# A change to a kernel

A Trainium2 kernel in Tile. Each change is traced through the code before it is run; then its result is given, and at the end why.

## The inputs

The reference program's inputs, by name, type and shape:

~~~text
L0_attn_x: float32 [16, 256, 256]
L0_attn_nu_log: float32 [32]
L0_attn_theta_log: float32 [32]
L0_attn_B_re: float32 [32, 256]
L0_attn_B_im: float32 [32, 256]
L0_attn_C_re: float32 [256, 32]
L0_attn_C_im: float32 [256, 32]
L0_attn_D: float32 [256]
L0_ffn_proj1: float32 [1024, 256]
L0_ffn_proj1_bias: float32 [1024]
L0_ffn_proj2: float32 [256, 1024]
L0_ffn_proj2_bias: float32 [256]
L0_ffn_gate_w: float32 [256, 8]
L1_attn_Wq: float32 [256, 3072]
L1_attn_Wkv_a: float32 [256, 128]
L1_attn_kv_norm_w: float32 [64]
L1_attn_Wkv_b: float32 [64, 4096]
L1_attn_Wo: float32 [2048, 256]
L1_ffn_base_w: float32 [256, 256]
L1_ffn_base_b: float32 [256]
L1_ffn_router_w: float32 [8, 256]
L1_ffn_router_b: float32 [8]
L1_ffn_lora_A: float32 [8, 256, 16]
L1_ffn_lora_B: float32 [8, 16, 256]
~~~

## The kernel

This version passes the check below. Parts that the changes do not touch are left out, as marked.

~~~python
import math
from contextlib import ExitStack
import numpy as np
import concourse.bass as bass
import concourse.tile as tile
from concourse import mybir
from concourse.masks import make_causal_mask, make_identity
from concourse._compat import with_exitstack
F32 = mybir.dt.float32
I32 = mybir.dt.int32
AF = mybir.ActivationFunctionType
ALU = mybir.AluOpType
AX = mybir.AxisListType
PSUM = bass.MemoryType.PSUM
P = 128
B, S, D = 16, 256, 256
NTOK = B * S
CH = 512
NCH = NTOK // CH
TPC = CH // P
NST = 32
FF = 1024
NFC = FF // P
NH = 16
NPAIR = NH // 2
NOPE, ROPE, VD, KVL = 128, 64, 128, 64
# ... lines 27 to 35 left out
def tile_two_layers(ctx: ExitStack, tc: tile.TileContext, d: dict, out: bass.AP):
    nc = tc.nc
    class InOrder:
        def __init__(self, engine):
            self.engine, self.last = engine, None
# ... lines 41 to 54 left out
    class Later:
        def __init__(self):
            self.todo, self.done, self.marks = [], 0, {}
        def mark(self, name):
            self.marks[name] = self.done + len(self.todo)
        def on(self, engine):
            later = self
            class Engine:
                def __getattr__(self, name):
                    return lambda *args, **kw: later.todo.append(
                        lambda: getattr(engine, name)(*args, **kw)
                    )
            return Engine()
        def write(self, n=None):
            if isinstance(n, str):
                n = self.marks[n] - self.done
            n = len(self.todo) if n is None else n
            for f in self.todo[:n]:
                f()
            del self.todo[:n]
            self.done += n
    pe = InOrder(nc.tensor)
    const = ctx.enter_context(tc.tile_pool(name="const", bufs=1))
    xpool = ctx.enter_context(tc.tile_pool(name="xres", bufs=1))
    w1 = ctx.enter_context(tc.tile_pool(name="w1", bufs=1))
    x_dram = d["x"].rearrange("b s d -> (b s) d")
    out_dram = out.rearrange("b s d -> (b s) d")
    X = []
    for ch in range(NCH):
        xt = xpool.tile([P, TPC, D], F32, tag=f"x{ch}", name=f"x{ch}")
        X.append(xt)
    def load_x(ch, e=nc.sync):
# ... lines 87 to 89 left out
    ident = const.tile([P, P], F32, tag="ident", name="ident")
# ... lines 91 to 101 left out
    wlat = w1.tile([P, 2, NH, KVL], F32, tag="wlat", name="wlat")
    wrope = w1.tile([P, 2, NH // 4, 2, 4, HR], F32, tag="wrope", name="wrope")
    wkva = w1.tile([P, 2, P], F32, tag="wkva", name="wkva")
    wout = w1.tile([P, NPAIR, D], F32, tag="wout", name="wout")
# ... lines 106 to 108 left out
    bb_bc = w1.tile([P, D], F32, tag="bb_bc", name="bb_bc")
# ... lines 110 to 134 left out
    def layer_norm(pool, src, dst, tag, v=nc.vector, g=nc.gpsimd, between=None):
        st = pool.tile([P, TPC, 6], F32, tag="ln_st", name=f"st_{tag}")
        mv = pool.tile([P, TPC, 2], F32, tag="ln_mv", name=f"mv_{tag}")
        ve = pool.tile([P, TPC], F32, tag="ln_ve", name=f"ve_{tag}")
# ... lines 139 to 152 left out
    def transpose_rows(psum, ptag, src, dst, tag, a=nc.scalar, v=nc.vector):
        for c in range(2):
            ps = psum.tile([P, CH], F32, tag=ptag, name=f"tp_{tag}_{c}")
# ... lines 156 to 163 left out
    def bc(ap, n):
        return ap.unsqueeze(1).to_broadcast([ap.shape[0], n, ap.shape[1]])
# ... lines 166 to 168 left out
    x1 = ctx.enter_context(tc.tile_pool(name="x1", bufs=2))
    ak = ctx.enter_context(tc.tile_pool(name="ak1", bufs=2))
    qm = ctx.enter_context(tc.tile_pool(name="qm1", bufs=2))
    qr = ctx.enter_context(tc.tile_pool(name="qr1", bufs=1))
    qp = ctx.enter_context(tc.tile_pool(name="q1", bufs=2))
    sp = InOrder(nc.sync)
    ve = InOrder(nc.vector)
    ac = InOrder(nc.scalar)
    gp = InOrder(nc.gpsimd)
    place = {}
    def m1(name, shape):
        return place["pool"].tile(shape, F32, tag=place["tag"], name=name)
# ... lines 181 to 185 left out
    def norm_begin(ch):
        k = chunks[ch]
        st = sm1.tile([P, TPC, 6], F32, tag="ln_st", name=f"st_1_{ch}")
        k.mv = sm1.tile([P, TPC, 2], F32, tag="ln_mv", name=f"mv_1_{ch}")
        v = sm1.tile([P, TPC], F32, tag="ln_ve", name=f"ve_1_{ch}")
        k.rs = sm1.tile([P, TPC], F32, tag="ln_rs", name=f"rs_1_{ch}")
        for j in range(TPC):
            ve.bn_stats(st[:, j, :], X[ch][:, j, :])
        for j in range(TPC):
            ve.bn_aggr(k.mv[:, j, :], st[:, j, :])
        ve.tensor_scalar(v, k.mv[:, :, 1], LN_EPS, None, ALU.add)
        gp.tensor_tensor(k.rs, v, mhalf, ALU.pow)
    def norm_end(ch):
        k = chunks[ch]
        k.xn = x1.tile([P, TPC, D], F32, tag="xn", name=f"xn1_{ch}", bufs=1)
        for j in range(TPC):
            ve.tensor_scalar(
                k.xn[:, j, :], X[ch][:, j, :], k.mv[:, j, 0:1], k.rs[:, j : j + 1],
                ALU.subtract, ALU.mult,
            )
    def transpose_chunk(ch):
        k = chunks[ch]
        k.xnT = x1.tile([P, 2, CH], F32, tag="xnT", name=f"xnT1_{ch}")
        for c in range(2):
            ps = m1(f"tp_1_{ch}_{c}", [P, CH])
            for j in range(TPC):
                pe.transpose(ps[:, j * P : (j + 1) * P], k.xn[:, j, c * P : (c + 1) * P], ident)
            ac.copy(k.xnT[:, c, :], ps)
    def kv_begin(ch):
        k = chunks[ch]
        k.pkv = pkv = m1(f"pkv_{ch}", [P, TPC, P])
        for j in range(TPC):
            for c in range(2):
                pe.matmul(
                    pkv[:, j, :], k.xnT[:, c, j * P : (j + 1) * P], wkva[:, c, :],
                    start=(c == 0), stop=(c == 1),
                )
        k.row = ak.tile([P, TPC, P], F32, tag="row", name=f"row_{ch}")
        k.tmp = tmp = ak.tile([P, 3, TPC, KVL], F32, tag="tmp", name=f"tmp_{ch}", bufs=1)
        sq, ra, rb = tmp[:, 0], tmp[:, 1], tmp[:, 2]
        ss = sm1.tile([P, TPC], F32, tag="ss", name=f"ss_{ch}")
        k.rk = sm1.tile([P, TPC], F32, tag="rk", name=f"rk_{ch}")
        ac.activation(sq, pkv[:, :, 0:KVL], AF.Square)
        x1_ = pkv[:, :, KVL : KVL + HR]
        x2_ = pkv[:, :, KVL + HR : P]
        ve.tensor_tensor(ra[:, :, 0:HR], x1_, rope_k[:, 0], ALU.mult)
        ve.tensor_tensor(ra[:, :, HR:ROPE], x2_, rope_k[:, 0], ALU.mult)
        ve.tensor_tensor(rb[:, :, 0:HR], x2_, rope_k[:, 1], ALU.mult)
        ve.tensor_tensor(rb[:, :, HR:ROPE], x1_, rope_k[:, 2], ALU.mult)
        ve.tensor_reduce(ss, sq, AX.X, ALU.add)
        ve.tensor_scalar(ss, ss, 1.0 / KVL, RMS_EPS, ALU.mult, ALU.add)
        gp.tensor_tensor(k.rk, ss, mhalf, ALU.pow)
        gp.tensor_tensor(k.row[:, :, KVL:P], ra, rb, ALU.add)
    def kv_end(ch):
        k = chunks[ch]
        sq = k.tmp[:, 0]
        ve.tensor_tensor(sq, k.pkv[:, :, 0:KVL], bc_in(k.rk, KVL), ALU.mult)
        ve.tensor_tensor(k.row[:, :, 0:KVL], sq, bc(kvw_bc, TPC), ALU.mult)
    def key_chunk(ch):
        k = chunks[ch]
        pk = m1(f"pk_{ch}", [P, CH])
        for j in range(TPC):
            pe.transpose(pk[:, j * P : (j + 1) * P], k.row[:, j, :], ident)
        k.kT = ak.tile([P, CH], F32, tag="kT", name=f"kT_{ch}")
        ac.copy(k.kT, pk)
    def router_chunk(ch):
        k = chunks[ch]
        lg = sm1.tile([P, TPC, NE], F32, tag="lg", name=f"lg_{ch}")
        mid = ak.tile([P, TPC, P], F32, tag="tmp", name=f"mid_{ch}", bufs=1)
        for jp in range(2):
# ... lines 256 to 267 left out
        def t3(name):
# ... lines 269 to 271 left out
        def first_max(l, n, between=None):
# ... lines 273 to 285 left out
        _, oh1 = first_max(lg, 1, exps)
        l2 = t3("l2")
        ve.scalar_tensor_tensor(l2, oh1, -3e38, lg, ALU.mult, ALU.add)
        _, oh2 = first_max(l2, 2)
# ... lines 290 to 300 left out
    G = 4
# ... lines 302 to 306 left out
    groups = [Group() for _ in range(NCH * NG)]
    def query_mm(n, t):
        q = groups[n]
        ch, g = divmod(n, NG)
        k = chunks[ch]
        if t == 0:
            q.qg = qp.tile([P, CH // 32, G, 32], F32, tag="qg", name=f"qg_{n}")
            q.rot = qr.tile([P, 2, CH], F32, tag="qrot", name=f"qrot_{n}")
            q.mul, q.ps = [None, None], [None] * 4
        q.ps[t] = ps = m1(f"pq_{n}_{t}", [P, CH])
        for c in range(2):
            if t < 2:
                w = wrope[:, c, g, t, :, :].rearrange("p h f -> p (h f)")
            else:
                h0 = g * G + 2 * (t - 2)
                w = wlat[:, c, h0 : h0 + 2, :]
            pe.matmul(ps, w, k.xnT[:, c, :], start=(c == 0), stop=(c == 1))
    def query_mul(n, t):
        q = groups[n]
        q.mul[t] = m = qm.tile([P, 2, CH], F32, tag="qmul", name=f"qmul_{n}_{t}")
        for r in range(2):
            ve.tensor_tensor(
                m[:, r, :].rearrange("p (b s) -> p b s", b=2),
                q.ps[t].rearrange("p (b s) -> p b s", b=2),
                bc(rot_q[:, r, :], 2), ALU.mult,
            )
    def query_lat(n, t):
        q = groups[n]
        for hh in range(2):
            ac.mul(
                q.qg[0:64, :, 2 * (t - 2) + hh, :],
                q.ps[t][64 * hh : 64 * hh + 64, :].rearrange("p (a q) -> p a q", q=32), SCALE,
            )
    def query_rot(n):
        q = groups[n]
        m0, m1_ = q.mul
        gp.tensor_tensor(q.rot[:, 0, :], m0[:, 0, :], m1_[:, 1, :], ALU.subtract)
        gp.tensor_tensor(q.rot[:, 1, :], m1_[:, 0, :], m0[:, 1, :], ALU.add)
    def query_move(n):
        q = groups[n]
        for r in range(2):
            for h in range(G):
                sp.dma_start(
                    q.qg[64 + 32 * r : 96 + 32 * r, :, h, :],
                    q.rot[32 * h : 32 * h + 32, r, :].rearrange("p (a q) -> p a q", q=32),
                )
    with ExitStack() as l0:
        w0 = l0.enter_context(tc.tile_pool(name="w0", bufs=1))
# ... lines 355 to 363 stand in the diff
        b1 = w0.tile([P, NFC], F32, tag="b1", name="b1")
        b2_bc = w0.tile([P, D], F32, tag="b2_bc", name="b2_bc")
        d_bc = w0.tile([P, D], F32, tag="d_bc", name="d_bc")
        bst = w0.tile([2 * NST, D], F32, tag="bst", name="bst")
        cst = w0.tile([P, D], F32, tag="cst", name="cst")
        sgn = w0.tile([P, 3], F32, tag="sgn", name="sgn")
        par = w0.tile([P, 2], F32, tag="par", name="par")
        p1d = d["proj1T"].rearrange("(c p) f -> p c f", p=P)
        p2d = d["proj2T"].rearrange("(c p) f -> p c f", p=P)
        s0 = InOrder(nc.sync)
        a0 = InOrder(nc.scalar)
        def load_p1(e, f0, f1):
            e.dma_start(p1T[:, :, f0:f1], p1d[:, :, f0:f1])
        load_p1(a0, 0, FF // 4)
        a0.dma_start(b1, d["proj1_b"])
        a0.dma_start(par, d["par"])
        load_p1(a0, FF // 4, FF // 2)
        for j in range(TPC):
            s0.dma_start(X[0][:, j, :], x_dram[j * P : (j + 1) * P, :])
        load_p1(s0, FF // 2, FF)
        a0.dma_start(sgn, d["signs"])
        s0.dma_start(bst, d["B_stack"][0 : 2 * NST, :])
        load_x(1, s0)
        for z in range(2):
            s0.dma_start(p2T[:, 4 * z : 4 * z + 4, :], p2d[:, 4 * z : 4 * z + 4, :])
        s0.dma_start(b2_bc, d["proj2_b"].partition_broadcast(P))
        s0.dma_start(d_bc, d["D"].partition_broadcast(P))
        s0.dma_start(cst, d["C_stack"][0])
        for ch in range(2, NCH):
            load_x(ch)
        load_layer1(wraw)
        def norm0(ch, between=None):
            xn = a2.tile([P, TPC, D], F32, tag="xn", name=f"xn0_{ch}")
            layer_norm(sm, X[ch], xn, f"0_{ch}", v0, g0, between)
            return xn
        def turn0(ch, xn):
            xnT = a2.tile([P, 2, CH], F32, tag="xnT", name=f"xnT0_{ch}")
            if ch == 1:
                transpose_rows(ps_mm, "mm", xn, xnT, f"0_{ch}", a0, v0)
            else:
                transpose_rows(ps_mm, "mm", xn, xnT, f"0_{ch}")
            return xnT
        v0 = InOrder(nc.vector)
        later = Later()
        g0 = InOrder(nc.gpsimd)
        pv, pa, pg = later.on(v0), later.on(a0), later.on(g0)
        def exp_of(x, n, tag):
            t = [w0.tile([P, n], F32, tag=f"e{tag}{i}", name=f"e{tag}{i}") for i in range(5)]
# ... lines 412 to 430 left out
        def tiny(name, n=1):
            return w0.tile([P, n], F32, tag=name, name=name)
# ... lines 433 to 441 left out
        prev = th
        for part in parts:
            pv.scalar_tensor_tensor(rr, k2, -part, prev, ALU.mult, ALU.add)
            prev = rr
# ... lines 446 to 453 left out
        pa.activation(chf, ab, AF.Sin, bias=halfpi, scale=-0.5)
# ... lines 455 to 472 left out
        def unit(k):
            c, s = rot[:, k, 0:1], rot[:, k, 1:2]
            pv.tensor_tensor(u, c, c, ALU.mult)
            pv.scalar_tensor_tensor(f, s, s, u, ALU.mult, ALU.add)
            pv.tensor_scalar(f, f, -0.5, 1.5, ALU.mult, ALU.add)
            pv.tensor_scalar(rot[:, k, :], rot[:, k, :], f, None, ALU.mult)
        pv.tensor_tensor(u, sh, sh, ALU.mult)
        pv.tensor_scalar(rot[:, 0, 0:1], u, -2.0, 1.0, ALU.mult, ALU.add)
        pv.tensor_scalar(rot[:, 0, 1:2], sh, chf, 2.0, ALU.mult, ALU.mult)
        unit(0)
        for k in range(1, 8):
            c, s = rot[:, k - 1, 0:1], rot[:, k - 1, 1:2]
            pv.tensor_tensor(u, s, s, ALU.mult)
            pv.scalar_tensor_tensor(rot[:, k, 0:1], c, c, u, ALU.mult, ALU.subtract)
            pv.tensor_scalar(rot[:, k, 1:2], s, c, 2.0, ALU.mult, ALU.mult)
            unit(k)
        ct = w0.tile([P, S], F32, tag="ct", name="ct")
        stb = w0.tile([P, S], F32, tag="stb", name="stb")
        dtmp = w0.tile([P, 2, S // 2], F32, tag="dtmp", name="dtmp")
        pv.memset(ct[:, 0:1], 1.0)
        pv.memset(stb[:, 0:1], 0.0)
        for k in range(8):
            n = 1 << k
            c, s = rot[:, k, 0:1], rot[:, k, 1:2]
            pv.tensor_scalar(dtmp[:, 0, :n], stb[:, :n], s, None, ALU.mult)
            pv.tensor_scalar(dtmp[:, 1, :n], ct[:, :n], s, None, ALU.mult)
            pv.scalar_tensor_tensor(
                ct[:, n : 2 * n], ct[:, :n], c, dtmp[:, 0, :n], ALU.mult, ALU.subtract
            )
            pv.scalar_tensor_tensor(
                stb[:, n : 2 * n], stb[:, :n], c, dtmp[:, 1, :n], ALU.mult, ALU.add
            )
        sns = w0.tile([P, S], F32, tag="sns", name="sns")
        pv.tensor_scalar(sns, stb, sgn[:, 1:2], -1.0, ALU.mult, ALU.mult)
        decay = w0.tile([P, S], F32, tag="decay", name="decay")
        pv.memset(decay, 1.0)
        pv.tensor_scalar(decay, decay, mag, None, ALU.mult)
        pv.memset(decay[:, 0:1], 0.0)
        def turn_b():
            psb = ps_mm.tile([P, 2, 2 * NST], F32, tag="mm", name="psb")
            for c in range(2):
                pe.transpose(
                    psb[:, c, :], bsc[:, c * P : (c + 1) * P], ident[0 : 2 * NST, 0 : 2 * NST]
                )
            a0.copy(bT, psb)
# ... lines 518 to 524 stand in the diff
            wqn, wo, wkb, wvb = big[:, 0], big[:, 1], small[:, 0], small[:, 1]
            nc.sync.dma_start(wqn, d["wq_nopeT"][hs].rearrange("h p e -> p h e"))
            nc.sync.dma_start(wkb, d["wkb_T"][:, hs, :])
            nc.sync.dma_start(wvb, d["wvb_T"][:, hs, :])
# ... lines 529 to 555 stand in the diff
                        ph, p1T[:, c, fc * P : (fc + 1) * P], xnT[:, c, :],
# ... lines 557 to 565 stand in the diff
            for b in range(2):
                for r in range(2):
                    i, o = 64 * b + 32 * (1 - r), 64 * b + 32 * r
# ... lines 569 to 615 stand in the diff
            for j2 in range(2):
                for b in range(2):
                    rows = slice(64 * b, 64 * b + 64)
                    pe.matmul(
                        py[b][:, j2, :], h[rows, j2 * P : (j2 + 1) * P], csc[rows, :],
# ... lines 621 to 631 stand in the diff
            st = sm.tile([P, TPC, 6], F32, tag="ln_st", name="st_0_0")
            mv = sm.tile([P, TPC, 2], F32, tag="ln_mv", name="mv_0_0")
            ve = sm.tile([P, TPC], F32, tag="ln_ve", name="ve_0_0")
            rs = sm.tile([P, TPC], F32, tag="ln_rs", name="rs_0_0")
            hT = [hpool.tile([P, CH], F32, tag="hT", name=f"hT_0_{fc}") for fc in range(NFC)]
            X0 = X[0]
            def warm():
                ps = ps_mm.tile([P, CH], F32, tag="mm", name="warm")
                for z in range(NWARM):
                    pe.matmul(ps[:, 0:P], ident, ident, start=True, stop=True)
            def stats(js):
                for j in js:
                    v0.bn_stats(st[:, j, :], X0[:, j, :])
                    v0.bn_aggr(mv[:, j, :], st[:, j, :])
                if js[-1] % 2:
                    z = slice(js[-1] - 1, js[-1] + 1)
                    v0.tensor_scalar(ve[:, z], mv[:, z, 1], LN_EPS, None, ALU.add)
                    g0.tensor_tensor(rs[:, z], ve[:, z], mhalf[:, z], ALU.pow)
            def apply(js):
                for j in js:
                    v0.tensor_scalar(
                        xn[:, j, :], X0[:, j, :], mv[:, j, 0:1], rs[:, j : j + 1],
                        ALU.subtract, ALU.mult,
                    )
            def turn(js):
                ps = ps_mm.tile([P, 2, 2 * P], F32, tag="mm", name=f"tp_0_0_{js[0]}")
                for c in range(2):
                    for j2, j in enumerate(js):
                        pe.transpose(
                            ps[:, c, j2 * P : (j2 + 1) * P], xn[:, j, c * P : (c + 1) * P], ident
                        )
                return ps
            def keep(js, ps):
                v0.tensor_copy(xnT[:, :, js[0] * P : (js[1] + 1) * P], ps)
            def hide(js, f0, f1):
                z = slice(js[0] * P, (js[1] + 1) * P)
                for fc in range(f0, f1):
                    ph = ps_mm.tile([P, 2 * P], F32, tag="mm", name=f"ph_0_{fc}_{js[0]}")
                    for c in range(2):
                        pe.matmul(
                            ph, p1T[:, c, fc * P : (fc + 1) * P], xnT[:, c, z],
                            start=(c == 0), stop=(c == 1),
                        )
                    a0.activation(hT[fc][:, z], ph, AF.Gelu, bias=b1[:, fc : fc + 1])
            warm()
            stats((0, 1))
            later.write(4)
            apply((0, 1))
            ps = turn((0, 1))
            stats((2,))
            keep((0, 1), ps)
            stats((3,))
            later.write(3)
            apply((2, 3))
            hide((0, 1), 0, 4)
            ps = turn((2, 3))
            later.write("exp")
            keep((2, 3), ps)
            hide((0, 1), 4, NFC)
            hide((2, 3), 0, NFC)
            xn2 = norm0(1, lambda: later.write("angle"))
            later.write("gain")
            xnT2 = turn0(1, xn2)
            later.write()
# ... lines 696 to 780 stand in the diff
    ps_sc = ctx.enter_context(tc.tile_pool(name="ps_sc", bufs=3, space=PSUM))
    a2 = ctx.enter_context(tc.tile_pool(name="a1", bufs=2))
    pp = ctx.enter_context(tc.tile_pool(name="p1", bufs=2))
    fix = ctx.enter_context(tc.tile_pool(name="fix1", bufs=1))
    dp = ctx.enter_context(tc.tile_pool(name="far1", bufs=3, space=bass.MemoryType.DRAM))
    def mid_chunk(ch):
        k = chunks[ch]
        pmT = m1(f"pmT_{ch}", [P, CH])
        for j in range(TPC):
            pe.transpose(pmT[:, j * P : (j + 1) * P], k.mg[:, j, :], ident)
        k.mT = a2.tile([P, CH], F32, tag="mT", name=f"mT_{ch}", bufs=1)
        ac.copy(k.mT, pmT)
    def gate_begin(ch, jp):
        k = chunks[ch]
        if jp == 0:
            k.g2 = a2.tile([P, TPC, D], F32, tag="g2", name=f"g2_{ch}")
        pg = m1(f"pg_{ch}_{jp}", [P, 2, D])
        for j2 in range(2):
            cols = slice((2 * jp + j2) * P, (2 * jp + j2 + 1) * P)
            for c in range(2):
                pe.matmul(
                    pg[:, j2, :], k.xnT[:, c, cols], wbase[:, c, :],
                    start=(c == 0), stop=False,
                )
            pe.matmul(pg[:, j2, :], k.mT[:, cols], wlb, start=False, stop=True)
        k.h = a2.tile([P, 2, D], F32, tag="h", name=f"h_{ch}_{jp}", bufs=1)
        ve.scalar_tensor_tensor(k.h, pg, 0.5, bc(bb_bc, 2), ALU.mult, ALU.add)
        ac.activation(k.g2[:, 2 * jp : 2 * jp + 2, :], k.h, AF.Tanh)
    def gate_end(ch, jp):
        k = chunks[ch]
        g = k.g2[:, 2 * jp : 2 * jp + 2, :]
        ve.scalar_tensor_tensor(g, g, 1.0, k.h, ALU.add, ALU.mult)
    PACK = (((7, 0), (6, 256)), ((5, 0), (4, 192), (3, 384)), ((2, 0), (1, 96), (0, 192)))
    WID = [P if a < 4 else S for a in range(NQ)]
    OFF = [sum(WID[:a]) for a in range(NQ)]
    nc.gpsimd.memset(kmask, 0.0)
    for h in range(G):
        nc.gpsimd.affine_select(
            out=kmask[32 * h : 32 * h + 32, :], in_=kmask[32 * h : 32 * h + 32, :],
            compare_op=ALU.is_ge, fill=-BIG, base=0, pattern=[[-1, 32]], channel_multiplier=1,
        )
    NPR = 2
    prs = [fix.tile([P, sum(WID)], F32, tag=f"pr{n}", name=f"pr{n}") for n in range(NPR)]
    for t in prs:
# ... lines 825 to 828 left out
    class Unit:
        def __init__(self, i):
            self.i = i
            self.ch, r = divmod(i, 2 * NG)
            self.g, self.b = divmod(r, 2)
            self.n = f"{self.ch}_{self.g}_{self.b}"
            self.pr = prs[i % NPR]
    def score_pack(u, pi):
# ... lines 837 to 860 left out
        for a, o in pack:
            w = 32 * (a + 1)
            ac.activation(
                u.pr[:, OFF[a] : OFF[a] + w], sc[:, o : o + w], AF.Exp,
                bias=u.nm[:, a : a + 1], accum_out=u.sr[:, a : a + 1],
# ... lines 866 to 873 left out
    THIRDS = ((0, 0), (4, 0), (4, 4))
    def turn(u, z):
        if z == 1:
            u.turned = pp.tile([P, 4, 3, P], F32, tag="turned", name=f"turned_{u.n}", bufs=2)
        a0, k0 = THIRDS[z]
# ... lines 879 to 897 left out
    def turn_here(u, z):
        if z == 1:
            new_pT(u)
        a0, k0 = THIRDS[z]
# ... lines 902 to 910 left out
    def values(u, e=None):
# ... lines 912 to 925 left out
        if b == 0:
            k.attT.append(a2.tile([P, 2, CH], F32, tag="attT", name=f"attT_{u.n}", bufs=6))
# ... lines 928 to 940 left out
    def finish_out(ch, j, last=False):
        k = chunks[ch]
        tag, bufs = (("o", 2), ("o", 2), ("h", 1), ("tmp", 1))[j if last else 0]
# ... lines 944 to 950 left out
    FINISH = (3, 4, 5, 7)
    units = [Unit(i) for i in range(LAST)]
    for i in range(LAST):
        ch, r = divmod(i, PER)
# ... lines 955 to 959 left out
        more = ch + 1 < NCH
        last = ch - 1 if ch and r in FINISH else None
# ... lines 962 to 1022 left out
    ch = NCH - 1
# ... lines 1024 to 1036 left out
        finish_out(ch, j, last=True)
def _layout(v):
# ... lines 1039 to 1054 left out
    r1, r2 = deint(wq[:, :, NOPE:])
# ... lines 1056 to 1080 left out
    one = np.ones((KVL, S), f4)
# ... lines 1082 to 1103 left out
~~~

## The check

Each version is built for the chip and then run in the instruction-level simulator with its race detector on. The run must end, and the outputs must be finite and agree with the reference within bounds. A version can fail by a data race, a semaphore race, a deadlock, NaN or inf, wrong values, a read of memory that it has not written, or a refusal by the build. The simulator fills memory that was never written with NaN and refuses most reads of bytes that still belong to an earlier tile. Tile gives a tile its slot at its first write; tiles of one tag take their slots in the order in which the code first writes them, while other ready work may be reordered; a deadlock over slots is found when the kernel is built.

## Change 1, to the kernel above

~~~diff
--- before.py
+++ after.py
@@ -355,9 +355,18 @@
         sm = l0.enter_context(tc.tile_pool(name="sm0", bufs=3))
         a2 = l0.enter_context(tc.tile_pool(name="a0", bufs=2))
         hpool = l0.enter_context(tc.tile_pool(name="h0", bufs=10))
-        ps_mm = l0.enter_context(tc.tile_pool(name="ps_mm", bufs=4, space=PSUM))
-        ps_y = l0.enter_context(tc.tile_pool(name="ps_y", bufs=2, space=PSUM))
-        ps_f = l0.enter_context(tc.tile_pool(name="ps_f", bufs=2, space=PSUM))
+        banks = l0.enter_context(tc.tile_pool(name="ps0", bufs=1, space=PSUM))
+        class Ring:
+            def __init__(self, *names):
+                self.names, self.n = names, 0
+            def tile(self, shape, dtype, tag, name):
+                self.n += 1
+                return banks.tile(
+                    shape, dtype, tag=self.names[(self.n - 1) % len(self.names)], name=name
+                )
+        ps_mm = Ring("r1", "r2", "r3", "x")
+        ps_y = Ring("f2", "f3")
+        ps_f = Ring("f0", "f1")
         wraw = [qm.tile([P, NH, ROPE], F32, tag="qmul", name=f"wraw{c}") for c in range(2)]
         p1T = w0.tile([P, 2, FF], F32, tag="p1T", name="p1T")
         p2T = w0.tile([P, NFC, D], F32, tag="p2T", name="p2T")
@@ -518,7 +527,8 @@
         csc = w0.tile([P, D], F32, tag="csc", name="csc")
         pv.tensor_scalar(csc, cst, sgn[:, 1:2], None, ALU.mult)
         HG = 4
-        def fold_heads(g):
+        folds = {}
+        def fold_load(g):
             hs = slice(g * HG, (g + 1) * HG)
             big = qp.tile([P, 2, HG, D], F32, tag="qg", name=f"wqn_wo{g}")
             small = qm.tile([P, 2, HG, KVL], F32, tag="qmul", name=f"wkb_wvb{g}")
@@ -529,27 +539,34 @@
             nc.sync.dma_start(
                 wo, d["Wo"][g * HG * P : (g + 1) * HG * P, :].rearrange("(h p) e -> p h e", p=P)
             )
-            psq = ps_mm.tile([P, 2, HG // 2, 2, KVL], F32, tag="mm", name=f"psq{g}")
+            folds[g] = wqn, wo, wkb, wvb
+        def fold_keys(g, ring, v):
+            wqn, wo, wkb, wvb = folds[g]
+            hs = slice(g * HG, (g + 1) * HG)
+            psq = ring.tile([P, 2, HG // 2, 2, KVL], F32, tag="mm", name=f"psq{g}")
             for h in range(HG):
                 for c in range(2):
                     pe.matmul(
                         psq[:, c, h // 2, h % 2, :], wqn[:, h, c * P : (c + 1) * P],
                         wkb[:, h, :], start=True, stop=True,
                     )
+            v.tensor_copy(wlat[:, :, hs, :], psq.rearrange("p c a b f -> p c (a b) f"))
+        def fold_values(g, ring, a):
+            wqn, wo, wkb, wvb = folds[g]
             prs = slice(g * HG // 2, (g + 1) * HG // 2)
-            nc.vector.tensor_copy(
-                wlat[:, :, hs, :], psq.rearrange("p c a b f -> p c (a b) f")
-            )
-            pso = ps_mm.tile([P, HG // 2, D], F32, tag="mm", name=f"pso{g}")
+            pso = ring.tile([P, HG // 2, D], F32, tag="mm", name=f"pso{g}")
             for h in range(HG):
                 pe.matmul(
                     pso[64 * (h % 2) : 64 * (h % 2) + 64, h // 2, :], wvb[:, h, :],
                     wo[:, h, :], start=True, stop=True,
                 )
-            nc.scalar.copy(wout[:, prs, :], pso)
-        def hidden(ch, xnT):
-            hT = []
-            for fc in range(NFC):
+            a.copy(wout[:, prs, :], pso)
+        def fold_heads(g):
+            fold_load(g)
+            fold_keys(g, ps_mm, nc.vector)
+            fold_values(g, ps_mm, nc.scalar)
+        def hidden(ch, xnT, hT, n=NFC):
+            for fc in range(len(hT), len(hT) + n):
                 ph = ps_mm.tile([P, CH], F32, tag="mm", name=f"ph_{ch}_{fc}")
                 for c in range(2):
                     pe.matmul(
@@ -557,9 +574,7 @@
                         start=(c == 0), stop=(c == 1),
                     )
                 ht = hpool.tile([P, CH], F32, tag="hT", name=f"hT_{ch}_{fc}")
-                (a0 if ch == 1 else nc.scalar).activation(
-                    ht, ph, AF.Gelu, bias=b1[:, fc : fc + 1]
-                )
+                a0.activation(ht, ph, AF.Gelu, bias=b1[:, fc : fc + 1])
                 hT.append(ht)
             return hT
         def swapped(dst, src):
@@ -569,47 +584,60 @@
                     v0.tensor_tensor(
                         dst[o : o + 32, :], src[i : i + 32, :], sns[i : i + 32, :], ALU.mult
                     )
-        def recur(ch, xnT):
-            pb = ps_mm.tile([P, S], F32, tag="mm", name=f"pb_{ch}")
+        def recur_mm(ch, xnT, ring):
+            pb = ring.tile([P, S], F32, tag="mm", name=f"pb_{ch}")
             for c in range(2):
                 for b in range(2):
                     pe.matmul(
                         pb[64 * b : 64 * b + 64, :], bT[:, c, :],
                         xnT[:, c, b * S : (b + 1) * S], start=(c == 0), stop=(c == 1),
                     )
+            return pb
+        def recur_in(ch, pb):
             v = a2.tile([P, S], F32, tag="v", name=f"v_{ch}")
             w = a2.tile([P, S], F32, tag="w", name=f"w_{ch}")
             v0.tensor_tensor(v, pb, ct, ALU.mult)
             swapped(w, pb)
-            nc.gpsimd.tensor_tensor(v, v, w, ALU.add)
+            return v, w
+        def recur_out(ch, v, w, ve, ge, between=None):
+            ge.tensor_tensor(v, v, w, ALU.add)
             g = a2.tile([P, S], F32, tag="g", name=f"g_{ch}")
-            nc.vector.tensor_tensor_scan(g, decay, v, 0.0, ALU.mult, ALU.add)
+            ve.tensor_tensor_scan(g, decay, v, 0.0, ALU.mult, ALU.add)
             swapped(w, g)
             h = a2.tile([P, S], F32, tag="hs", name=f"hs_{ch}")
-            nc.vector.tensor_tensor(h, g, ct, ALU.mult)
-            nc.gpsimd.tensor_tensor(h, h, w, ALU.subtract)
+            ve.tensor_tensor(h, g, ct, ALU.mult)
+            if between:
+                between()
+            ge.tensor_tensor(h, h, w, ALU.subtract)
             return h
+        def recur(ch, xnT):
+            v, w = recur_in(ch, recur_mm(ch, xnT, ps_mm))
+            return recur_out(ch, v, w, nc.vector, nc.gpsimd)
+        def mix_mm(ch, jp, hT, e):
+            pf = ps_f.tile([P, 2, D], F32, tag="pf", name=f"pf_{ch}_{jp}")
+            for fc in range(NFC):
+                for j2 in range(2):
+                    cols = slice((2 * jp + j2) * P, (2 * jp + j2 + 1) * P)
+                    e.matmul(
+                        pf[:, j2, :], hT[fc][:, cols], p2T[:, fc, :],
+                        start=(fc == 0 and j2 == 0), stop=(fc == NFC - 1),
+                        skip_group_check=True,
+                    )
+            return pf
         def mix(ch, jp, hT):
-            pf = ps_f.tile([P, 2, D], F32, tag="pf", name=f"pf_{ch}_{jp}")
-            for j2 in range(2):
-                cols = slice((2 * jp + j2) * P, (2 * jp + j2 + 1) * P)
-                for fc in range(NFC):
-                    pe.matmul(
-                        pf[:, j2, :], hT[fc][:, cols], p2T[:, fc, :],
-                        start=(fc == 0), stop=(fc == NFC - 1),
-                    )
+            pf = mix_mm(ch, jp, hT, pe)
             zf = a2.tile([P, 2, D], F32, tag="zf", name=f"zf_{ch}_{jp}", bufs=3)
             nc.vector.tensor_tensor(zf, pf, bc(b2_bc, 2), ALU.add)
-            if ch:
+            if ch == NCH - 1:
                 nc.scalar.activation(zf, zf, AF.Silu)
             return zf
         def direct(ch, xn, g=nc.gpsimd):
-            dx = []
+            t = a2.tile([P, TPC, D], F32, tag="dx", name=f"dx_{ch}")
+            dx = [t[:, 2 * b : 2 * b + 2, :] for b in range(2)]
             for b in range(2):
-                dx.append(a2.tile([P, 2, D], F32, tag="dx", name=f"dx_{ch}_{b}", bufs=4))
                 g.tensor_tensor(dx[b], xn[:, 2 * b : 2 * b + 2, :], bc(d_bc, 2), ALU.mult)
-            return dx
-        def outs(ch, h, dx):
+            return dx if ch in (0, 1, NCH - 1) else t
+        def outs(ch, h, dx, v=nc.vector):
             py = [
                 ps_y.tile([P, 2, D], F32, tag="py", name=f"py_{ch}_{b}") for b in range(2)
             ]
@@ -621,11 +649,245 @@
                         start=True, stop=True,
                     )
             for b in range(2):
-                nc.vector.tensor_tensor(dx[b], py[b], dx[b], ALU.add)
-        def finish0(ch, jp, dx, zf):
+                v.tensor_tensor(dx[b], py[b], dx[b], ALU.add)
+        def finish0(ch, jp, dx, zf, e=nc.gpsimd):
             js = slice(2 * jp, 2 * jp + 2)
-            nc.gpsimd.tensor_tensor(dx[jp], dx[jp], zf, ALU.mult)
-            nc.gpsimd.tensor_tensor(X[ch][:, js, :], X[ch][:, js, :], dx[jp], ALU.add)
+            e.tensor_tensor(dx[jp], dx[jp], zf, ALU.mult)
+            e.tensor_tensor(X[ch][:, js, :], X[ch][:, js, :], dx[jp], ALU.add)
+        FH, DH = FF // 2, D // 2
+        class Fast:
+            pass
+        fw = Fast()
+        fw.dx = {}
+        def a1(r, c):
+            return p1T[:, c, FH * r : FH * (r + 1)]
+        def b2(k, n):
+            return p2T[:, 4 * k : 4 * k + 4, DH * n : DH * (n + 1)]
+        def fast_weights1():
+            w12 = x1.tile([P, 2, FH], F32, tag="xnT", name="w12")
+            w56 = x1.tile([P, 2, FH], F32, tag="xn", name="w56", bufs=1)
+            fw.w = {1: w12[:, 0], 2: w12[:, 1], 5: w56[:, 0], 6: w56[:, 1]}
+            fw.w[7] = ak.tile([P, FH], F32, tag="kT", name="w7")
+            g = nc.gpsimd
+            g.tensor_tensor(fw.w[1], a1(0, 0), a1(1, 1), ALU.add)
+            g.tensor_tensor(fw.w[5], a1(0, 0), a1(0, 1), ALU.add)
+            g.tensor_tensor(fw.w[2], a1(1, 0), a1(1, 1), ALU.add)
+            g.tensor_tensor(fw.w[6], a1(0, 0), a1(1, 0), ALU.subtract)
+            g.tensor_tensor(fw.w[7], a1(1, 1), a1(0, 1), ALU.subtract)
+            fw.w[3], fw.w[4] = a1(0, 0), a1(1, 1)
+            x36 = ak.tile([P, 2, S], F32, tag="row", name="x36")
+            x417 = ak.tile([P, 3, S], F32, tag="tmp", name="x417", bufs=1)
+            fw.x = {3: x36[:, 0], 6: x36[:, 1], 4: x417[:, 0], 1: x417[:, 1], 7: x417[:, 2]}
+            misc = qr.tile([P, 2, CH], F32, tag="qrot", name="misc")
+            fw.f = misc[:, 0, :].rearrange("p (i s) -> p i s", i=2)
+            fw.db = misc[:, 1, 0:DH]
+        def fast_weights2():
+            t12 = x1.tile([P, 2, 4, DH], F32, tag="xnT", name="t12")
+            fw.t = {1: t12[:, 0], 2: t12[:, 1]}
+            fw.t[3] = ak.tile([P, 4, DH], F32, tag="row", name="t3")
+            fw.t[4] = ak.tile([P, 4, DH], F32, tag="kT", name="t4")
+            g = nc.gpsimd
+            g.tensor_tensor(fw.t[1], b2(0, 1), b2(0, 0), ALU.subtract)
+            g.tensor_tensor(fw.t[2], b2(1, 1), fw.t[1], ALU.subtract)
+            g.tensor_tensor(fw.t[4], fw.t[2], b2(1, 0), ALU.subtract)
+            g.tensor_tensor(fw.t[3], b2(1, 1), b2(0, 1), ALU.subtract)
+            g.tensor_tensor(fw.db, b2_bc[:, DH:D], b2_bc[:, 0:DH], ALU.subtract)
+        def fast_tokens(xnT, which):
+            b = lambda c, t: xnT[:, c, S * t : S * (t + 1)]
+            how = {
+                4: (b(1, 0), b(0, 0), ALU.subtract), 3: (b(0, 1), b(1, 1), ALU.subtract),
+                1: (b(0, 0), b(1, 1), ALU.add), 6: (b(0, 0), b(0, 1), ALU.add),
+                7: (b(1, 0), b(1, 1), ALU.add),
+            }
+            for m in which:
+                v0.tensor_tensor(fw.x[m], *how[m])
+        steps = {}
+        def hid(q, bank, m, first):
+            for ii in range(2):
+                fc = 2 * q.h + ii
+                pe.matmul(
+                    bank[:, ii, :], fw.w[m][:, fc * P : (fc + 1) * P], q.xs[m],
+                    start=first and ii == 0, stop=m not in (3, 4), skip_group_check=True,
+                )
+        def hid_a(t, xnT):
+            q = steps[t] = Fast()
+            q.h = t % 2
+            q.xs = dict(fw.x)
+            q.xs[5], q.xs[2] = xnT[:, 1, S:CH], xnT[:, 0, 0:S]
+            q.r = [banks.tile([P, 2, S], F32, tag=f"r{n}", name=f"r{n}_{t}") for n in (1, 2, 3)]
+            hid(q, q.r[1], 4, True)
+            hid(q, q.r[0], 3, True)
+            hid(q, q.r[2], 1, True)
+            c4 = hpool.tile([P, 2, S], F32, tag="hT", name=f"c4_{t}")
+            q.a = {}
+            q.a[0, 0] = c4
+            a0.copy(c4, q.r[1])
+            v0.tensor_tensor(fw.f, q.r[0], c4, ALU.add)
+            v0.tensor_tensor(fw.f, fw.f, q.r[2], ALU.add)
+        def gelu(q, k, a, src):
+            for ii in range(2):
+                fc = 4 * k + 2 * q.h + ii
+                a0.activation(a[:, ii, :], src[:, ii, :], AF.Gelu, bias=b1[:, fc : fc + 1])
+        def hid_c(t):
+            q = steps[t]
+            hid(q, q.r[0], 5, False)
+            hid(q, q.r[1], 2, False)
+            for n, key in ((0, (1, 0)), (1, (0, 1))):
+                q.a[key] = a = hpool.tile([P, 2, S], F32, tag="hT", name=f"a{key[0]}{key[1]}_{t}")
+                gelu(q, key[1], a, q.r[n])
+        def hid_e(t):
+            q = steps[t]
+            hid(q, q.r[1], 6, False)
+            hid(q, q.r[0], 7, False)
+            q.a[1, 1] = hpool.tile([P, 2, S], F32, tag="hT", name=f"a11_{t}")
+            for n, key in ((1, (1, 1)), (0, (0, 0))):
+                v0.tensor_tensor(q.a[key], fw.f, q.r[n], ALU.subtract)
+                gelu(q, key[1], q.a[key], q.a[key])
+        def sums(t):
+            q = steps[t]
+            q.s = {n: hpool.tile([P, 2, S], F32, tag="hT", name=f"s{n}_{t}") for n in (1, 2)}
+            a = q.a
+            g0.tensor_tensor(q.s[1], a[1, 0], a[1, 1], ALU.add)
+            g0.tensor_tensor(a[1, 0], a[0, 0], a[1, 0], ALU.subtract)
+            q.s[3] = a[1, 0]
+            g0.tensor_tensor(q.s[2], q.s[1], a[0, 0], ALU.subtract)
+        def sum4(t):
+            q = steps[t]
+            g0.tensor_tensor(q.a[0, 1], q.a[0, 1], q.s[2], ALU.subtract)
+            q.s[4] = q.a[0, 1]
+        def out_bank(ch, n):
+            return banks.tile([P, 2, 2, DH], F32, tag=f"f{n}", name=f"f{n}_{ch}")
+        def prod(q, bank, z, left, right, first=False):
+            for ii in range(2):
+                for j2 in range(2):
+                    pe.matmul(
+                        bank[:, z, j2, :], left[:, ii, j2 * P : (j2 + 1) * P],
+                        right[:, 2 * q.h + ii, :],
+                        start=first and q.h == 0 and ii == 0 and j2 == 0,
+                        stop=q.h == 1 and ii == 1, skip_group_check=True,
+                    )
+        outs_of = {}
+        def out_a(t):
+            q = steps[t]
+            if q.h == 0:
+                outs_of[t // 2] = [out_bank(t // 2, n) for n in range(4)]
+            f = outs_of[t // 2]
+            prod(q, f[0], 0, q.a[0, 1], b2(1, 0), True)
+            prod(q, f[0], 1, q.a[0, 0], b2(0, 0))
+            prod(q, f[1], 0, q.a[1, 1], fw.t[4], True)
+        def out_b(t):
+            q, f = steps[t], outs_of[t // 2]
+            prod(q, f[2], 0, q.s[1], fw.t[1], True)
+            prod(q, f[2], 1, q.s[3], fw.t[3])
+        def out_c(t):
+            q, f = steps[t], outs_of[t // 2]
+            prod(q, f[3], 0, q.s[2], fw.t[2], True)
+            prod(q, f[3], 1, q.s[4], b2(1, 1))
+        class Out:
+            pass
+        def zf_early(ch):
+            o, f = Out(), outs_of[ch]
+            o.dx = [fw.dx[ch][:, 2 * b : 2 * b + 2, :] for b in range(2)]
+            o.z = [
+                a2.tile([P, 2, D], F32, tag="zf", name=f"zf_{ch}_{t}", bufs=3) for t in range(2)
+            ]
+            o.u = w0.tile([P, 2, DH], F32, tag="dtmp", name=f"u_{ch}")
+            o.u3 = w0.tile([P, 2, DH], F32, tag="stb", name=f"u3_{ch}")
+            o.p5 = w0.tile([P, 2, DH], F32, tag="cst", name=f"p5_{ch}")
+            v0.tensor_tensor(o.u, f[0][:, 1], bc(b2_bc[:, 0:DH], 2), ALU.add)
+            v0.tensor_tensor(o.z[0][:, :, 0:DH], o.u, f[0][:, 0], ALU.add)
+            v0.tensor_tensor(o.p5, f[2][:, 0], bc(fw.db, 2), ALU.add)
+            return o
+        def zf_mid(ch, o):
+            f = outs_of[ch]
+            v0.tensor_tensor(o.u, o.u, f[3][:, 0], ALU.add)
+            v0.tensor_tensor(o.u3, o.u, f[2][:, 1], ALU.add)
+            v0.tensor_tensor(o.z[1][:, :, 0:DH], o.u3, f[1][:, 0], ALU.subtract)
+        def zf_late(ch, o, e):
+            f = outs_of[ch]
+            e.tensor_tensor(o.u, o.u, o.p5, ALU.add)
+            e.tensor_tensor(o.z[1][:, :, DH:D], o.u3, o.p5, ALU.add)
+            v0.tensor_tensor(o.z[0][:, :, DH:D], o.u, f[3][:, 1], ALU.add)
+        X_RING = Ring("x")
+        def middle(ch, xn, xnT, xn2, fill, out1):
+            t = 2 * ch
+            prev = ch > 2
+            if prev:
+                sums(t - 1)
+            hid_a(t, xnT)
+            out_a(t - 1) if prev else fill.write(8)
+            v, w = recur_in(ch, recur_mm(ch, xnT, X_RING))
+            hid_c(t)
+            out_b(t - 1) if prev else fill.write(4)
+            def rest():
+                if prev:
+                    sum4(t - 1)
+                    finish0(ch - 2, 1, out1.dx, out1.z[1], g0)
+                fw.dx[ch] = direct(ch, xn, g0)
+            h = recur_out(ch, v, w, v0, g0, rest)
+            xnT2 = a2.tile([P, 2, CH], F32, tag="xnT", name=f"xnT0_{ch + 1}")
+            def turn_half(c):
+                ps = X_RING.tile([P, CH], F32, tag="mm", name=f"tp_0_{ch + 1}_{c}")
+                for j in range(TPC):
+                    pe.transpose(
+                        ps[:, j * P : (j + 1) * P], xn2[:, j, c * P : (c + 1) * P], ident
+                    )
+                a0.copy(xnT2[:, c, :], ps)
+            turn_half(0)
+            hid_e(t)
+            if prev:
+                o = zf_early(ch - 1)
+                out_c(t - 1)
+            else:
+                fill.write()
+                o = out1
+                o.z.append(a2.tile([P, 2, D], F32, tag="zf", name="zf_1_1", bufs=3))
+                v0.tensor_tensor(o.z[1], o.pf, bc(b2_bc, 2), ALU.add)
+            turn_half(1)
+            if prev:
+                zf_mid(ch - 1, o)
+            else:
+                outs(ch - 1, o.h, o.dx, v0)
+            t += 1
+            if prev:
+                zf_late(ch - 1, o, g0)
+            sums(t - 1)
+            hid_a(t, xnT)
+            for z in o.z:
+                a0.activation(z, z, AF.Silu)
+            out_a(t - 1)
+            dx = fw.dx[ch]
+            def out_y(j2):
+                py = X_RING.tile([P, 2, D], F32, tag="mm", name=f"py_{ch}_{j2}")
+                for b in range(2):
+                    rows = slice(64 * b, 64 * b + 64)
+                    pe.matmul(
+                        py[:, b, :], h[rows, j2 * P : (j2 + 1) * P], csc[rows, :],
+                        start=True, stop=True,
+                    )
+                both = dx.rearrange("p (b j) e -> p b j e", b=2)[:, :, j2, :]
+                v0.tensor_tensor(both, py, both, ALU.add)
+            if ch < NCH - 2:
+                fast_tokens(xnT2, (4, 3, 1))
+            out_y(0)
+            hid_c(t)
+            out_b(t - 1)
+            out_y(1)
+            sum4(t - 1)
+            if ch < NCH - 2:
+                xn3 = norm0(ch + 2)
+            else:
+                xn3 = None
+            finish0(ch - 1, 0, o.dx, o.z[0], g0)
+            hid_e(t)
+            if ch < NH // HG:
+                fold_keys(ch, X_RING, v0)
+            if ch < NCH - 2:
+                fast_tokens(xnT2, (6, 7))
+            out_c(t - 1)
+            if ch < NH // HG:
+                fold_values(ch, X_RING, a0)
+            return xnT2, xn3, o
         def start():
             xn = a2.tile([P, TPC, D], F32, tag="xn", name="xn0_0")
             xnT = a2.tile([P, 2, CH], F32, tag="xnT", name="xnT0_0")
@@ -696,85 +958,91 @@
             return xn, xnT, hT, xn2, xnT2
         xn, xnT, hT, xn2, xnT2 = start()
         spread_rope(wraw, g0)
-        for ch in range(NCH):
-            last = ch == NCH - 1
-            if last:
-                place.update(pool=ps_mm, tag="mm")
-                norm_begin(0)
-                norm_end(0)
-                norm_begin(1)
-            if ch > 1:
-                hT = hidden(ch, xnT)
-            if last:
-                transpose_chunk(0)
-            if ch == 0:
-                zf = [mix(ch, jp, hT) for jp in range(2)]
-                turn_b()
-                dx0 = direct(0, xn, g0)
-                xn3 = norm0(2)
-                hT = hidden(1, xnT2)
-                for z in zf:
-                    a0.activation(z, z, AF.Silu)
-                g = recur(ch, xnT)
-                fold_heads(ch)
-                h0, zf0 = g, zf
-            else:
-                if ch == 1:
-                    xn2 = xn3
-                elif ch + 1 < NCH:
-                    xn2 = norm0(ch + 1)
-                g = recur(ch, xnT)
-                if ch < NH // HG:
-                    fold_heads(ch)
-                if ch == 1:
-                    zf = mix(ch, 0, hT)
-                    outs(0, h0, dx0)
-                    for jp in range(2):
-                        finish0(0, jp, dx0, zf0[jp])
-                if ch + 1 < NCH:
-                    xnT2 = turn0(ch + 1, xn2)
-                if last:
-                    kv_begin(0)
-                    norm_end(1)
-                if ch > 1:
-                    zf = mix(ch, 0, hT)
-                if last:
-                    kv_end(0)
-                    router_chunk(0)
-                    key_chunk(0)
-                if ch == 1:
-                    zf = [zf, mix(ch, 1, hT)]
-                    dx = direct(ch, xn)
-                    outs(ch, g, dx)
-                    for jp in range(2):
-                        finish0(ch, jp, dx, zf[jp])
-                else:
-                    dx = direct(ch, xn)
-                    outs(ch, g, dx)
-                    if last:
-                        query_mm(0, 0)
-                        query_mul(0, 0)
-                        query_mm(0, 1)
-                        query_mul(0, 1)
-                        query_rot(0)
-                        query_move(0)
-                    finish0(ch, 0, dx, zf)
-                    zf = mix(ch, 1, hT)
-                    if last:
-                        ve.tensor_scalar(bb_bc, bb_bc, 0.5, None, ALU.mult)
-                        query_mm(0, 2)
-                        query_lat(0, 2)
-                        query_mm(0, 3)
-                        query_lat(0, 3)
-                        query_mm(1, 0)
-                        query_mul(1, 0)
-                        query_mm(1, 1)
-                        query_mul(1, 1)
-                        query_rot(1)
-                        query_mm(1, 2)
-                        query_lat(1, 2)
-                    finish0(ch, 1, dx, zf)
-            xn, xnT = xn2, xnT2
+        zf = [mix(0, jp, hT) for jp in range(2)]
+        turn_b()
+        dx = direct(0, xn, g0)
+        xn3 = norm0(2)
+        hT = hidden(1, xnT2, [])
+        for z in zf:
+            a0.activation(z, z, AF.Silu)
+        g = recur(0, xnT)
+        fold_heads(0)
+        h1 = recur(1, xnT2)
+        fold_heads(1)
+        fast_weights1()
+        xnT = turn0(2, xn3)
+        out1 = Out()
+        out1.z = [mix(1, 0, hT)]
+        outs(0, g, dx)
+        for jp in range(2):
+            finish0(0, jp, dx, zf[jp])
+        out1.dx, out1.h = direct(1, xn2), h1
+        fast_tokens(xnT, (4, 3, 1, 6, 7))
+        fast_weights2()
+        xn, xn2 = xn3, norm0(3)
+        for g in range(2, NH // HG):
+            fold_load(g)
+        fill = Later()
+        out1.pf = mix_mm(1, 1, hT, fill.on(pe))
+        o = out1
+        for ch in range(2, NCH - 1):
+            xnT2, xn3, o = middle(ch, xn, xnT, xn2, fill, o)
+            xn, xn2, xnT = xn2, xn3, xnT2
+        ch = NCH - 1
+        place.update(pool=ps_mm, tag="mm")
+        norm_begin(0)
+        t = 2 * ch - 1
+        sums(t)
+        hT = []
+        hidden(ch, xnT, hT, 2)
+        out_a(t)
+        hidden(ch, xnT, hT, 2)
+        out_b(t)
+        sum4(t)
+        finish0(ch - 2, 1, o.dx, o.z[1], g0)
+        z6 = zf_early(ch - 1)
+        hidden(ch, xnT, hT, 1)
+        out_c(t)
+        zf_mid(ch - 1, z6)
+        norm_end(0)
+        zf_late(ch - 1, z6, v0)
+        hidden(ch, xnT, hT, 3)
+        for z in z6.z:
+            a0.activation(z, z, AF.Silu)
+        norm_begin(1)
+        transpose_chunk(0)
+        g = recur(ch, xnT)
+        for jp in range(2):
+            finish0(ch - 1, jp, z6.dx, z6.z[jp], v0)
+        kv_begin(0)
+        norm_end(1)
+        zf = mix(ch, 0, hT)
+        kv_end(0)
+        router_chunk(0)
+        key_chunk(0)
+        dx = direct(ch, xn)
+        outs(ch, g, dx)
+        query_mm(0, 0)
+        query_mul(0, 0)
+        query_mm(0, 1)
+        query_mul(0, 1)
+        query_rot(0)
+        query_move(0)
+        finish0(ch, 0, dx, zf)
+        zf = mix(ch, 1, hT)
+        ve.tensor_scalar(bb_bc, bb_bc, 0.5, None, ALU.mult)
+        query_mm(0, 2)
+        query_lat(0, 2)
+        query_mm(0, 3)
+        query_lat(0, 3)
+        query_mm(1, 0)
+        query_mul(1, 0)
+        query_mm(1, 1)
+        query_mul(1, 1)
+        query_rot(1)
+        query_mm(1, 2)
+        query_lat(1, 2)
+        finish0(ch, 1, dx, zf)
     place.update(
         pool=ctx.enter_context(tc.tile_pool(name="ps_m1", bufs=5, space=PSUM)), tag="m1"
     )
~~~

### Trace

1. The diff, hunk by hunk.
- Hunk 1: `ps_mm`, `ps_y`, `ps_f` become `Ring` objects over one PSUM pool `banks` (bufs=1) with tags r1, r2, r3, x, f0 to f3.
- Hunk 2: `fold_heads` is split and `fold_load` only issues DMAs into `qg` and `qmul` tiles.
- Hunk 3: `fold_keys` and `fold_values` take a ring. `hidden` takes a list and a count.
- Hunk 4: the Gelu always goes through `a0`.
- Hunk 5: `recur` is split. `mix_mm` interleaves two groups in one bank. Silu stays in `mix` only for chunk 7. `dx` becomes one [P, 4, D] tile with bufs 2.
- Hunk 6: a Strassen form of both layer-0 matmuls (`hid_*`, `prod`, `zf_*`) and `middle`, with a new `out_y` on tag x. Layer-1 tags are borrowed for weights.
- Hunk 7: the chunk loop is replaced by a prologue, `middle` for ch 2 to 6, and a tail for ch 7.

2. PSUM space. There are eight tags of one slot each, and every tile is at most 512 fp32 per partition ([P,2,256], [P,2,2,128], [P,512]). That is eight banks of 2 KiB, which fits exactly.

3. Flags in `mix_mm`. `start=(fc == 0 and j2 == 0)` clears the bank's bits once. The j2=1 matmul at fc=0 finds columns 256 to 511 clear and overwrites. The Trainium skill, "PSUM — Partial Sum Buffer", gives this as a working idiom for disjoint columns. `hid` (start at ii=0 only) and `prod` (start at h=0, ii=0, j2=0 of the first half z) follow the same form. `f[0][:, 1]` is first written without start, after the clear, so it overwrites.

4. First-layer algebra. Write a, b, c, d = a1(0,0), a1(0,1), a1(1,0), a1(1,1), and p, q, r, s = b(0,0), b(0,1), b(1,0), b(1,1).
- r0 = M3+M5 = a(q−s)+(a+b)s = aq+bs, stored as key (1,0): tokens 1, features 0, bias fc 2h+ii.
- r1 = M4+M2 = d(r−p)+(c+d)p = cp+dr, key (0,1), bias 4+2h+ii.
- `fw.f` = M1+M3+M4, read before `hid_c` adds to the banks.
- Key (1,1) = M1+M3−M2−(a−c)(p+q) = cq+ds.
- Key (0,0) = M1+M4−M5−(d−b)(r+s) = ap+br.

All four are right. The mid-group reads are of one tile, so Tile orders them against the later matmuls.

5. Second-layer algebra. P1 = A00·B00, P2 = A01·B10, S1 = A10+A11, S2 = S1−A00, S3 = A00−A10, S4 = A01−S2. T1 = B01−B00, T2 = B11−T1, T4 = T2−B10, T3 = B11−B01.
- z0 low = P1+P2+b_lo.
- z1 low = P1+P6+P7−P4+b_lo.
- z1 high = u3+p5, with bias b_lo+`fw.db` = b_hi.
- z0 high = P1+P6+P5+P3+b_hi.

This is Winograd's form. `out_a` reads `a[0,1]` before `sum4` overwrites it in code order, so S4 does not leak into P2.

6. Slots of `hT` (10). Does the first middle trip run out? In ch=2, chunk 1's eight tiles are live and c4, a10 take slots 9 and 10. a01 needs an old tile freed. `mix_mm` is fc-major, and `fill.write(8)` runs fc 0 to 3 before `hid_c`, freeing four. In steady state `sums(t-1)` makes 6 tiles for that step, c4 makes 7, `out_a` frees a00 and a11, and a10, a01, a11 of step t bring the count to at most 8. In the tail, step 13 holds 6, then 4 after `out_a`, then 3 after `out_b`, while `hidden` adds 2, 2, 1 and then 3 after `out_c`. No count passes 10.

7. Slots of `dx` (2) and `zf` (3). In ch=2, dx_2 takes dx_0's slot, freed by `finish0(0, …)`. In ch=3, `rest` runs `finish0(1, 1, …)` on `g0` before `direct(3)`, which frees dx_1. For `zf` in ch=3, zf_1_1 is released in `rest` and zf_1_0 at the end of ch=2, so the two new tiles fit. In the tail, `finish0(5, 1)` precedes `zf_early(6)`. None of these writers waits on a later reader.

8. Borrowed tags. `xnT` of `x1` holds w12 and t12. w12 is last read in step 13's `hid_c`, and t12 in `out_c(13)`, both before `transpose_chunk(0)`. w56 holds the single `xn` slot until `hid_e(13)`, before `norm_end(0)`. `qg` tiles for heads 2 and 3 are written after `fold_heads(0)` and `(1)` have released theirs. `dtmp`, `stb` and `cst` are last read inside `later.write()`. Their sizes of 256 fp32 match. `fast_tokens(xnT2, (4, 3, 1))` overwrites x4, x3, x1 after `hid_a(t)` used them, and x6, x7 after `hid_e`. Its limit `ch < NCH - 2` is right, since chunk 7 uses `hidden`. SBUF growth is nil: `dx` is 8 KiB before and after.

9. Rings in the tail. `ps_f` has been called four times, so pf_7_0 takes f0 after `zf_early(6)` has read it. `pkv` stays live on one `ps_mm` tag until `kv_end(0)`, and no `m1` call lies between. The PSUM allocations of `router_chunk` are left out.

10. `outs` against `out_y`. In the old `outs`, each b has its own tile: `py = [ps_y.tile(...) for b in range(2)]`, with `rows = slice(64 * b, 64 * b + 64)`. In `out_y` the roles are swapped: one tile per j2, `py = X_RING.tile([P, 2, D], …)`, which is 512 fp32 and so one bank. For ch=2, j2=0:
- b=0: stationary `h[0:64, 0:128]`, moving `csc[0:64, :]`, output columns 0 to 255, partitions 0 to 127.
- b=1: stationary `h[64:128, 0:128]`, moving `csc[64:128, :]`, output columns 256 to 511, partitions 0 to 127.

The operands start at partitions 0 and 64, so the matmuls sit in row tiles 0 and 64. Both write all four quadrants of bank x.

11. Does anything hold b=1 until b=0 has finished? The two `pe.matmul` calls are adjacent with nothing between them. Their columns are disjoint, so there is no data dependence, and two TensorE instructions get queue order only. The Trainium skill, "TensorE: Matmul & The Clock Gate", says matmuls in distinct row groups run concurrently, starting nanoseconds apart. The PSUM page of the Trainium skill says two such writes into one bank and quadrant raise a collision at four or more fp32 columns. Here each writes 256. The body of `InOrder` is left out, and no printed line adds a completion wait. This is a PSUM bank conflict, first in `out_y(0)` of ch=2 and ten times in all.

12. Remaining places. `recur_mm` and `fold_values` split output partitions by 64, which are column tiles in different quadrants and are allowed. The two `start=True` matmuls in `out_y` do not accumulate, so the cleared bits cost nothing. Each VectorE op in `zf_*` and `hid_*` takes at most one PSUM input, and the `g0` ops touch only SBUF. Every zf gets Silu once: chunk 0 in the prologue, chunks 1 to 5 in `middle`, chunks 6 and 7 in the tail.

13. Weighing. Algebra, flags and slot counts close, and no build refusal follows from the printed lines. The unordered row-tile pair in bank x occurs on every schedule and is met in the first middle trip. Strassen rounding is a lesser possibility and shows only at the end. The version is expected to fail as a PSUM bank conflict.

Verdict before the run: it fails with a data race (chance of passing: 17 in 100).

### Result

The version failed with a data race.

~~~text
PsumBankConflict: PSUM bank conflict (core 0): PE WRITE(py_2_0_947) and the earlier PE WRITE(py_2_0_947) both use PSUM bank 3, partitions 0-31, and nothing orders them: the earlier instruction is PE instruction #231 and engine PE is only synchronized with PE instructions through #208. PSUM collision: two Tensor Engine matmuls from different row tiles (stationary operands at SBUF partitions 0 and 64, tiling mode 64x128) write the same PSUM bank quadrant (partitions 0-127 and 0-127) without ordering. The PE array runs different row tiles of one tiling mode concurrently; on trn2 this is NRT error 1004 (PSUM_COLLISION) at 4 or more fp32 columns per matmul and silently wrong sums at 1-2 columns.
Prior Instruction I-948 :  PE Matmult wait:S[Pool_49]>=47 out=[dt.float32@py_2_0_947_set:[[512, 128], [1, 256]]] in=[dt.float32@csc_212_set:[[256, 64], [1, 256]], dt.float32@hs_2_864_set:[[256, 64], [1, 128]]] start_tensor_calc=True stop_tensor_calc=True tile_size=(64, 128) tile_position=(0, 0) 
Current Instruction I-949 :  PE Matmult out=[dt.float32@py_2_0_947_set+256:[[512, 128], [1, 256]]] in=[dt.float32@csc_212_set+16384:[[256, 64], [1, 256]], dt.float32@hs_2_864_set+16384:[[256, 64], [1, 128]]] start_tensor_calc=True stop_tensor_calc=True tile_size=(64, 128) tile_position=(64, 0)  update:S[PE_49]+=10
~~~

## Trying a fix

Steps 10 and 11 already found this. The message's `py_2_0` is the tile of `out_y(0)` at `ch=2`: I-948 is b=0 at row tile 0, I-949 is b=1 at row tile 64, both in bank 3. The repair gives each tile one `b`, so one row tile.

~~~diff
--- before.py
+++ after.py
@@ -858,14 +858,14 @@
             out_a(t - 1)
             dx = fw.dx[ch]
-            def out_y(j2):
-                py = X_RING.tile([P, 2, D], F32, tag="mm", name=f"py_{ch}_{j2}")
-                for b in range(2):
-                    rows = slice(64 * b, 64 * b + 64)
+            def out_y(b):
+                py = X_RING.tile([P, 2, D], F32, tag="mm", name=f"py_{ch}_{b}")
+                rows = slice(64 * b, 64 * b + 64)
+                for j2 in range(2):
                     pe.matmul(
-                        py[:, b, :], h[rows, j2 * P : (j2 + 1) * P], csc[rows, :],
+                        py[:, j2, :], h[rows, j2 * P : (j2 + 1) * P], csc[rows, :],
                         start=True, stop=True,
                     )
-                both = dx.rearrange("p (b j) e -> p b j e", b=2)[:, :, j2, :]
-                v0.tensor_tensor(both, py, both, ALU.add)
+                half = dx[:, 2 * b : 2 * b + 2, :]
+                v0.tensor_tensor(half, py, half, ALU.add)
             if ch < NCH - 2:
                 fast_tokens(xnT2, (4, 3, 1))
~~~

Both matmuls of a call now use one row tile, so queue order suffices. The call with `b=1` takes slot `x` only after `v0` has read the tile of `b=0`, which separates the two row tiles. The four products land in the same `dx` blocks as `outs` gives them. Tile count, size and place in the code are unchanged, so no new deadlock is expected. The remaining risk is a fault later in the run that this stop hid. Chance of passing: 86 in 100.

The patched version passed the check.

The run confirms that one row tile per `py` ends the reported conflict, and it met no second fault; the patched version was not run on a chip. The patch cures the fault: the same matmuls are grouped by `b`, and the two batches meet in bank x only across a read by `v0`. It gives up the side-by-side run of the two row tiles.

## Why change 1 failed

The deciding rule is in the Trainium skill, "PSUM — Partial Sum Buffer": different row tiles of one tiling mode may not write one bank quadrant without order between them. At this width a chip would raise the collision error, so the harm is real. The original `outs` slices its rows in the same way, but `py[b]` gave each row tile its own tile and so its own bank.

The trace in hindsight. Steps 10 and 11 decided it.

Step 6 has one false count: "then 3 after `out_b`". Step 13 holds 6 tiles. `out_a` frees a00 and a11, leaving 4, and `out_b` frees s1 and s3, leaving 2. The limit of 10 still holds. Step 8 misnames the `qg` tiles: `fold_load(2)` and `fold_load(3)` load head groups 2 and 3, which are heads 8 to 15, not heads 2 and 3.

Step 11 rested on the left-out body of `InOrder`; the message shows it adds no completion wait. Step 9 left the PSUM allocations of `router_chunk` open. The patched version keeps that call and the Strassen arithmetic, which settles both doubts for this check.

To carry over. When a change regroups which matmuls share a PSUM tile, compare the start partitions of their SBUF operands. Matmuls from different row tiles of one tiling mode that write the same 32-partition quadrant of one bank need separate PSUM tiles, or a wait or an explicit drain between them, even when their columns are disjoint.
